# A change to a kernel

A Trainium2 kernel in Tile. Each change is traced through the code before it is run; then its result is given, and at the end why.

## The inputs

From the reference program:

~~~python
kernel_name = 'mk_recurrent_d1_jaxref_r4_6749d9'
~~~

The reference program's inputs, by name, type and shape:

~~~text
L0_attn_x: float32 [8, 512, 512]
L0_attn_Wq: float32 [512, 512]
L0_attn_bq: float32 [512]
L0_attn_Wk: float32 [512, 512]
L0_attn_bk: float32 [512]
L0_attn_Wv: float32 [512, 512]
L0_attn_bv: float32 [512]
L0_attn_Wo: float32 [512, 512]
L0_attn_bo: float32 [512]
L0_ffn_SU_ug: float32 [512]
L0_ffn_SU_dp: float32 [2048]
L0_ffn_Wscale_ug: float32 [4096]
L0_ffn_Wscale_dp: float32 [512]
L0_ffn_W_up: float32 [2048, 512]
L0_ffn_W_gate: float32 [2048, 512]
L0_ffn_W_down: float32 [512, 2048]
~~~

## The kernel

This version passes the check below.

~~~python
from contextlib import ExitStack, contextmanager
import concourse.bass as bass
import concourse.tile as tile
from concourse import mybir
from concourse.masks import make_identity
from concourse._compat import with_exitstack
F32 = mybir.dt.float32
AF = mybir.ActivationFunctionType
ALU = mybir.AluOpType
PSUM = bass.MemoryType.PSUM
DRAM = bass.MemoryType.DRAM
P1, P2, P7, P3, P4, P5, P6 = range(7)
@with_exitstack
def kernel_body(
    ctx: ExitStack,
    tc: tile.TileContext,
    x: bass.AP,
    wq_t: bass.AP,
    wk_t: bass.AP,
    wv_t: bass.AP,
    wo_t: bass.AP,
    wup_t: bass.AP,
    wgate_t: bass.AP,
    wdown_t: bass.AP,
    cols: bass.AP,
    bo: bass.AP,
    wscale_dp: bass.AP,
    out: bass.AP,
):
    nc = tc.nc
    P = 128
    B, L, D = x.shape
    FF = wup_t.shape[1]
    KD = D // P
    NT = L // P
    NF = FF // P
    NG = NF // 2
    NU = NG // 2
    H = L // 2
    EPS = 1e-5
    QSCALE = 32 ** -0.5
    const = ctx.enter_context(tc.tile_pool(name="const", bufs=1))
    xop = ctx.enter_context(tc.tile_pool(name="xop", bufs=1))
    hop = ctx.enter_context(tc.tile_pool(name="hop", bufs=2))
    wpool = ctx.enter_context(tc.tile_pool(name="wpool", bufs=4))
    xin = ctx.enter_context(tc.tile_pool(name="xin", bufs=1))
    t8 = ctx.enter_context(tc.tile_pool(name="t8", bufs=6))
    snap = ctx.enter_context(tc.tile_pool(name="snap", bufs=6))
    small = ctx.enter_context(tc.tile_pool(name="small", bufs=2))
    ps = ctx.enter_context(tc.tile_pool(name="ps", bufs=2, space=PSUM))
    dram = ctx.enter_context(tc.tile_pool(name="dram", bufs=1, space=DRAM))
    @contextmanager
    def background(behind=150):
        at = tc.cur_priority
        tc.cur_priority = at + behind
        yield
        tc.cur_priority = at
    cols_sb = const.tile([P, cols.shape[1]], F32, tag="cols", name="cols_sb")
    offs = {}
    at = 0
    for name, n in (
        ("bq", KD), ("bk", KD), ("bv", KD), ("su_ug", KD),
        ("su_dp", NF), ("w_up", NF), ("w_gate", NF),
    ):
        offs[name] = at
        at += n
    def col(name, i, n=1):
        return cols_sb[:, offs[name] + i : offs[name] + i + n]
    bo_c = const.tile([P, KD], F32, tag="bo_c", name="bo_c")
    wsc_c = const.tile([P, KD], F32, tag="wsc_c", name="wsc_c")
    ident = const.tile([P, P], F32, tag="ident", name="ident")
    had = const.tile([P, P], F32, tag="had", name="had")
    ones = const.tile([P, 1], F32, tag="ones", name="ones")
    su_ug = const.tile([P, KD], F32, tag="su_ug", name="su_ug")
    su_dp = const.tile([P, NF], F32, tag="su_dp", name="su_dp")
    def load_x(b, t=None, parts=1):
        if t is None:
            t = xin.tile([P, NT, D], F32, tag="x", name=f"x_{b}")
        n = NT // parts
        for i in range(0, NT, n):
            nc.sync.dma_start(
                t[:, i : i + n], x[b, i * P : (i + n) * P, :].rearrange("(n p) d -> p n d", p=P)
            )
        return t
    def layernorm(b, xt, parts=1):
        n = NT // parts
        for i in range(0, NT, n):
            mv = small.tile([P, n, 2], F32, tag="mv", name=f"mv_{b}_{i}")
            for t in range(n):
                st = small.tile([P, 6], F32, tag="st", name=f"st_{b}_{i}_{t}")
                nc.vector.bn_stats(st, xt[:, i + t, :])
                nc.vector.bn_aggr(mv[:, t, :], st)
            rstd = small.tile([P, n], F32, tag="rstd", name=f"rstd_{b}_{i}")
            nc.vector.tensor_scalar(rstd, mv[:, :, 1], EPS, None, ALU.add)
            nc.scalar.activation(rstd, rstd, AF.Sqrt)
            nc.vector.reciprocal(rstd, rstd)
            for t in range(n):
                nc.vector.tensor_scalar(
                    xt[:, i + t, :], xt[:, i + t, :], mv[:, t, 0:1], rstd[:, t : t + 1],
                    ALU.subtract, ALU.mult,
                )
    def transposed(b, xt, xo):
        s = b % 2
        for t in range(NT):
            pt = ps.tile([P, KD, P], F32, tag="t", name=f"pt_{b}_{t}")
            for c in range(KD):
                nc.tensor.transpose(pt[:, c, :], xt[:, t, c * P : (c + 1) * P], ident)
            q = 2 * (t // 2)
            o = xo[:, :, q : q + 2, t % 2 * P : t % 2 * P + P]
            if s == 0:
                nc.scalar.copy(o[:, P1 : P2 + 1], pt.rearrange("p (h j) t -> p h j t", h=2))
            else:
                b12, b22 = pt[:, 0:2], pt[:, 2:4]
                nc.scalar.copy(o[:, P3], b22)
                nc.vector.tensor_tensor(o[:, P5], b12, o[:, P1], ALU.subtract)
                nc.vector.tensor_tensor(o[:, P6], b22, o[:, P5], ALU.subtract)
                nc.vector.tensor_tensor(o[:, P7], o[:, P3], b12, ALU.subtract)
        if s == 1:
            o = xo[:, :, 0:4]
            nc.vector.tensor_tensor(o[:, P4], o[:, P2], o[:, P6], ALU.subtract)
    def inner_tokens(xo):
        nc.vector.tensor_tensor(xo[:, :, P5], xo[:, :, P7], xo[:, :, P1], ALU.subtract)
        nc.vector.tensor_tensor(xo[:, :, P6], xo[:, :, P3], xo[:, :, P5], ALU.subtract)
        nc.vector.tensor_tensor(xo[:, :, P4], xo[:, :, P2], xo[:, :, P6], ALU.subtract)
    def inner_t3(xo, factors):
        for i in factors:
            nc.vector.tensor_tensor(xo[:, i, P7], xo[:, i, P3], xo[:, i, P7], ALU.subtract)
    def encode_tokens(eng, o):
        eng.tensor_tensor(o[..., P5, :], o[..., P7, :], o[..., P1, :], ALU.subtract)
        eng.tensor_tensor(o[..., P6, :], o[..., P3, :], o[..., P5, :], ALU.subtract)
        eng.tensor_tensor(o[..., P4, :], o[..., P2, :], o[..., P6, :], ALU.subtract)
        eng.tensor_tensor(o[..., P7, :], o[..., P3, :], o[..., P7, :], ALU.subtract)
    def encode_weights(eng, w):
        eng.tensor_tensor(w[:, :, P5, :], w[:, :, P7, :], w[:, :, P4, :], ALU.add)
        eng.tensor_tensor(w[:, :, P6, :], w[:, :, P5, :], w[:, :, P1, :], ALU.subtract)
        eng.tensor_tensor(w[:, :, P3, :], w[:, :, P2, :], w[:, :, P6, :], ALU.subtract)
        eng.tensor_tensor(w[:, :, P7, :], w[:, :, P1, :], w[:, :, P7, :], ALU.subtract)
    kept = {}
    def new_w(name):
        return wpool.tile([P, 2, 7, P], F32, tag="w", name=f"w_{name}")
    def keep_w(name, w):
        d = dram.tile([P, 2 * 7 * P], F32, tag=f"d_{name}", name=f"d_{name}")
        nc.sync.dma_start(d, w.rearrange("p j s e -> p (j s e)"))
        kept[name] = d
        return w
    def stream_w(name):
        w = new_w(name)
        nc.sync.dma_start(w.rearrange("p j s e -> p (j s e)"), kept[name])
        return w
    def raw_w(name, src, n0, dn, step, c0, dc, eng):
        w = new_w(name)
        for a in range(2):
            tiles = src[:, c0 + a * dc : c0 + a * dc + P].rearrange("(n p) e -> p n e", p=P)
            for b in range(2):
                n = n0 + b * dn
                place = (P1, P2, P7, P4)[2 * a + b]
                nc.sync.dma_start(w[:, :, place, :], tiles[:, n : n + step + 1 : step])
        encode_weights(eng, w)
        return keep_w(name, w)
    def inner_w(u, i):
        w = xin.tile([P, 2, 7, P], F32, tag="x", name=f"w2_{u}_{i}")
        for lane, m in enumerate(("gate", "up")):
            for a in range(2):
                d = kept[f"{m}_{u + a * NU}"][:, :].rearrange("p (j s e) -> p j s e", j=2, s=7)
                place = (slice(P1, P2 + 1), slice(P7, P4 + 1, 2))[a]
                nc.sync.dma_start(w[:, lane, place, :], d[:, :, i, :])
        encode_weights(nc.vector, w)
        keep_w(f"gu_{u}_{i}", w)
    agenda = []
    now = [0, 0]
    def at(place, fn):
        agenda.append((now[0] + place, now[1], fn))
        now[1] += 1
    def advance(n):
        now[0] += n
        while agenda and min(agenda)[0] < now[0]:
            step = min(agenda, key=lambda e: e[:2])
            agenda.remove(step)
            step[2]()
    def drain():
        advance(max([0] + [e[0] + 1 - now[0] for e in agenda]))
    def bank(tag, name, n):
        return ps.tile([P, n, L // n], F32, tag=tag, bufs={"px": 3, "py": 1, "pz": 2}[tag], name=f"{tag}_{name}")
    def group(name, ws, rhs, dst, then, bias=(None, None), early=None, at_x=None, add=False, done=None):
        n = len(ws)
        u = n
        def product(p, i, first, ks=None):
            for k in ks or range(n):
                r = rhs(k, i)
                nc.tensor.matmul(
                    p.rearrange("p a t -> p (a t)") if len(r.shape) == 2 else p, ws[k][:, i, :], r,
                    start=(first and k == 0), stop=(k == n - 1), skip_group_check=True,
                )
        def snapshot(what, i):
            s = snap.tile([P, L], F32, tag="s", name=f"{what}_{name}")
            b = bias[min(i, 1)]
            p = px.rearrange("p a t -> p (a t)")
            if add:
                nc.vector.tensor_tensor(s, p, dst[i], ALU.add)
            elif b is None:
                nc.scalar.copy(s, p)
            else:
                nc.scalar.activation(s, p, AF.Identity, bias=b)
            return s
        def output(i, s, p):
            nc.vector.tensor_tensor(dst[i], s, p.rearrange("p a t -> p (a t)"), ALU.add)
            if done:
                done(i)
        px, py, pz = (bank(t, name, 2) for t in ("px", "py", "pz"))
        sums = {}
        def p1(ks=None):
            product(px, P1, True, ks)
            if ks is None or n - 1 in ks:
                sums["a"] = snapshot("sa", 0)
        def p2():
            product(py, P2, True)
            output(0, sums["a"], py)
        def p6():
            product(px, P6, False)
            sums["b"] = snapshot("sb", 1)
        def p7(ks=None):
            product(pz, P7, True, ks)
        def p5():
            product(px, P5, False)
            sums["c"] = snapshot("sc", 2)
            output(2, sums["c"], pz)
        def p3():
            product(px, P3, False)
            if at_x:
                at_x(px.rearrange("p a t -> p (a t)"))
        def p4():
            product(pz, P4, False)
            output(1, sums["b"], pz)
            if then:
                then(px.rearrange("p a t -> p (a t)"))
        if early:
            a, b = range(early), range(early, n)
            at(0, lambda: p1(a))
            at(u, lambda: p7(a))
            late = max([u] + [e[0] - now[0] for e in agenda])
            at(late, lambda: p1(b))
            at(late, lambda: p7(b))
            at(late, p6)
            at(late + u, p2)
            at(late + 2 * u, p5)
        else:
            at(0, p1)
            at(u, p2)
            at(3 * u, p6)
            at(5 * u, p7)
            at(6 * u, p5)
        at(9 * u, p3)
        at(11 * u, p4)
        advance(7 * u)
    def block_product(name, w, x, out, add, done):
        px, py, pz = (bank(t, name, 2) for t in ("px", "py", "pz"))
        sums = {}
        def product(p, i, first):
            for lane in range(2):
                nc.tensor.matmul(
                    p[:, lane], w[:, lane, i, :], x[:, i, :],
                    start=(first and lane == 0), stop=True, skip_group_check=True,
                )
        def read(what, m, q):
            s = snap.tile([P, 2, H], F32, tag="s", name=f"{what}_{name}")
            if add is None:
                nc.scalar.copy(s, px)
            else:
                nc.vector.tensor_tensor(s, px, add[:, m, :, q], ALU.add)
            return s
        def p1():
            product(px, P1, True)
            sums["a"] = read("sa", 0, 0)
        def p2():
            product(py, P2, True)
            nc.vector.tensor_tensor(out[:, 0, :, 0], sums["a"], py, ALU.add)
        def p7():
            product(pz, P7, True)
        def p6():
            product(px, P6, False)
            sums["b"] = read("sb", 1, 0)
        def p5():
            product(px, P5, False)
            sums["c"] = read("sc", 1, 1)
            nc.vector.tensor_tensor(out[:, 1, :, 1], sums["c"], pz, ALU.add)
        def p3():
            product(px, P3, False)
            if add is None:
                nc.scalar.copy(out[:, 0, :, 1], px)
            else:
                nc.vector.tensor_tensor(out[:, 0, :, 1], px, add[:, 0, :, 1], ALU.add)
        def p4():
            product(pz, P4, False)
            nc.vector.tensor_tensor(out[:, 1, :, 0], sums["b"], pz, ALU.add)
            if done:
                done()
        for place, fn in ((0, p1), (2, p2), (3, p7), (4, p6), (8, p5), (12, p3), (13, p4)):
            at(place, fn)
        advance(7)
    def x_rhs(xo):
        return lambda k, i: xo[:, i, k : k + 3 : 2, :]
    def attention(p, xo, get_w, between):
        co = hop.tile([P, 2, 7, L], F32, tag="h", name=f"co_{p}")
        n = iter(range(6))
        def project(m, g, then):
            w = get_w(m, g)
            r = t8.tile([P, 2, 2, L], F32, tag="t", name=f"{m}_{p}_{g}")
            b = (col("b" + m, g), col("b" + m, g + 2))
            def whole(px):
                nc.scalar.activation(r[:, 0, 1], px, AF.Identity, bias=b[0])
                then(r)
            group(
                f"{m}_{p}_{g}", [w[:, 0], w[:, 1]], x_rhs(xo),
                (r[:, 0, 0], r[:, 1, 0], r[:, 1, 1]), whole, b,
            )
            between(next(n))
        def elu_plus_one(r, name):
            neg = t8.tile([P, 2, 2, L], F32, tag="t", name=f"neg_{name}")
            for h in range(2):
                nc.vector.tensor_scalar(neg[:, h], r[:, h], 0.0, None, ALU.min)
                nc.scalar.activation(neg[:, h], neg[:, h], AF.Exp)
                nc.vector.scalar_tensor_tensor(r[:, h], r[:, h], 0.0, neg[:, h], ALU.max, ALU.add)
        def heads(g):
            phi = {}
            def with_k(k):
                phi["k"] = k
                elu_plus_one(k, f"k_{p}_{g}")
            def with_v(v):
                k = phi["k"]
                for h in range(2):
                    nc.gpsimd.tensor_tensor(v[:, h], v[:, h], k[:, h], ALU.mult)
                    for s in range(2):
                        nc.vector.tensor_tensor_scan(
                            k[:, h, s], ones.to_broadcast([P, L]), v[:, h, s], 0.0, ALU.mult, ALU.add
                        )
            def with_q(q):
                k = phi["k"]
                elu_plus_one(q, f"q_{p}_{g}")
                for h in range(2):
                    nc.vector.scalar_tensor_tensor(
                        co[:, g, h : h + 3 : 2, :], k[:, h], QSCALE, q[:, h], ALU.mult, ALU.mult
                    )
                encode_tokens(nc.gpsimd, co[:, g])
            project("k", g, with_k)
            project("v", g, with_v)
            project("q", g, with_q)
        for g in range(2):
            heads(g)
        return co
    def put_by(name, t):
        d = dram.tile([P, 4 * L], F32, tag=f"d_{name}", name=f"d_{name}")
        nc.sync.dma_start(d, t.rearrange("p o s t -> p (o s t)"))
        kept[name] = d
    def fetch(name):
        t = t8.tile([P, 2, 2, L], F32, tag="t", name=name)
        nc.sync.dma_start(t.rearrange("p o s t -> p (o s t)"), kept[name])
        return t
    def project_out(p, co, get_w):
        def out_tiles(g):
            w = get_w("o", g)
            b = (bo_c[:, g : g + 1], bo_c[:, g + 2 : g + 3])
            r = t8.tile([P, 2, 2, L], F32, tag="t", name=f"o_{p}_{g}")
            def whole(px):
                nc.scalar.activation(r[:, 0, 1], px, AF.Identity, bias=b[0])
                put_by(f"s_{p}_{g}", r)
            group(
                f"o_{p}_{g}", [w[:, 0], w[:, 1]], lambda k, i: co[:, k, i, :],
                (r[:, 0, 0], r[:, 1, 0], r[:, 1, 1]), whole, b,
            )
        for g in range(2):
            out_tiles(g)
    def hidden(p, f, xo, ho, get_w):
        w = get_w("gate", f)
        g = t8.tile([P, 2, 2, L], F32, tag="t", name=f"g_{p}_{f}")
        def with_gate(px):
            nc.scalar.activation(g[:, 0, 0], g[:, 0, 0], AF.Silu, scale=col("w_gate", f))
            nc.scalar.activation(g[:, 0, 1], px, AF.Silu, scale=col("w_gate", f))
            nc.scalar.activation(g[:, 1], g[:, 1], AF.Silu, scale=col("w_gate", f + NG))
        group(
            f"gate_{p}_{f}", [w[:, 0], w[:, 1]], x_rhs(xo),
            (g[:, 0, 0], g[:, 1, 0], g[:, 1, 1]), with_gate,
        )
        w = get_w("up", f)
        r = t8.tile([P, 2, 2, L], F32, tag="t", name=f"u_{p}_{f}")
        def with_up(px):
            nc.gpsimd.tensor_tensor(ho[:, P1], g[:, 0, 0], r[:, 0, 0], ALU.mult)
            nc.vector.tensor_tensor(ho[:, P7], g[:, 0, 1], px, ALU.mult)
            nc.gpsimd.tensor_tensor(ho[:, P2 : P3 + 1 : 2], g[:, 1], r[:, 1], ALU.mult)
            encode_tokens(nc.gpsimd, ho)
        group(
            f"up_{p}_{f}", [w[:, 0], w[:, 1]], x_rhs(xo),
            (r[:, 0, 0], r[:, 1, 0], r[:, 1, 1]), with_up,
        )
    def hidden_unit(p, u, xo, ho, get_w, last):
        def new(name):
            return t8.tile([P, 2, 2, 2, H], F32, tag="t", name=f"{name}_{p}_{u}")
        def outer(i, out, add=None, done=None):
            w = get_w("gu", (u, i))
            block_product(f"gu_{p}_{u}_{i}", w, xo[:, i], out, add, done)
        def whole(t, lane):
            return t[:, :, lane].rearrange("p m q t -> p m (q t)")
        def sub(eng, c, a, b):
            eng.tensor_tensor(ho[:, :, c], ho[:, :, a], ho[:, :, b], ALU.subtract)
        def gated(t, a, s, eng):
            g = whole(t, 0)
            for m in range(2):
                nc.scalar.activation(g[:, m], g[:, m], AF.Silu, scale=col("w_gate", u + m * NU + a * NG))
            eng.tensor_tensor(ho[:, :, (P1, P7, P2, P3)[2 * a + s]], g, whole(t, 1), ALU.mult)
        eng = nc.vector if last else nc.gpsimd
        ra, rv, ru1 = new("a"), new("v"), new("u1")
        rest = {}
        def with_u1():
            rest["u3"] = r = new("u3")
            for m in range(2):
                nc.gpsimd.tensor_tensor(r[:, m], ru1[:, m], rv[:, m], ALU.add)
        def with_r():
            for m in range(2):
                nc.gpsimd.tensor_tensor(rv[:, m], rv[:, m], rr[:, m], ALU.add)
            gated(rv, 1, 1, nc.gpsimd)
        def with_c12():
            gated(rest["u3"], 0, 1, eng)
            sub(eng, P5, P7, P1)
            sub(eng, P6, P3, P5)
            sub(eng, P7, P3, P7)
        def with_c21():
            gated(ru1, 1, 0, eng)
            sub(eng, P4, P2, P6)
        outer(P1, ra)
        outer(P5, rv)
        outer(P6, ru1, ra, with_u1)
        outer(P2, ra, ra, lambda: gated(ra, 0, 0, nc.gpsimd))
        rr = new("r")
        outer(P7, rr, ru1, with_r)
        while "u3" not in rest:
            advance(1)
        outer(P3, rest["u3"], rest["u3"], with_c12)
        outer(P4, ru1, rr, with_c21)
    def down(p, half, hos, get_w, ds, ss):
        def out_tiles(g):
            ws = [get_w("down", (g, 2 * half + k)) for k in range(2)]
            wl = [ws[k // 2][:, k % 2] for k in range(4)]
            places = ((0, 0), (1, 0), (1, 1))
            eng = (nc.gpsimd, nc.vector)[g]
            if half:
                d, r = ds[g], ss[g]
            else:
                d = t8.tile([P, 2, 2, L], F32, tag="t", name=f"dn_{p}_{g}")
            def gated(o, s):
                nc.scalar.activation(
                    d[:, o, s], d[:, o, s], AF.Silu, scale=wsc_c[:, g + 2 * o : g + 2 * o + 1]
                )
                eng.tensor_tensor(r[:, o, s], r[:, o, s], d[:, o, s], ALU.mult)
            def at_x(px):
                if half == 0:
                    nc.scalar.copy(d[:, 0, 1], px)
                else:
                    nc.vector.tensor_tensor(d[:, 0, 1], d[:, 0, 1], px, ALU.add)
                    gated(0, 1)
            group(
                f"dn_{p}_{half}_{g}", wl, lambda k, i: hos[k // 2][:, k % 2, i, :],
                [d[:, o, s] for o, s in places],
                None if half else (lambda px: put_by(f"d_{p}_{g}", d)),
                early=(None if g else 3 if p == 0 else 2), at_x=at_x, add=(half == 1),
                done=(lambda i: gated(*places[i])) if half else None,
            )
        for g in range(2):
            out_tiles(g)
    def load_y(p, s):
        y = t8.tile([P, NT, D], F32, tag="t", name=f"y_{p}_{s}")
        nc.sync.dma_start(y, x[2 * p + s].rearrange("(n p) d -> p n d", p=P))
        return y
    def finish(p, ss, ys):
        for s in (1, 0):
            for t in range(NT):
                y = ys[s][:, t]
                pt = ps.tile([P, KD, P], F32, tag="t", name=f"po_{p}_{s}_{t}")
                for o in range(KD):
                    nc.tensor.transpose(pt[:, o, :], ss[o % 2][:, o // 2, s, t * P : (t + 1) * P], ident)
                nc.vector.tensor_tensor(y, y, pt.rearrange("p o t -> p (o t)"), ALU.add)
                nc.sync.dma_start(out[2 * p + s, t * P : (t + 1) * P, :], y)
    def butterfly(eng, dst, src, h):
        s = src.rearrange("p (a t h) e -> p a t (h e)", t=2, h=h)
        d = dst.rearrange("p (a t h) e -> p a t (h e)", t=2, h=h)
        eng.tensor_tensor(d[:, :, 0], s[:, :, 0], s[:, :, 1], ALU.add)
        eng.tensor_tensor(d[:, :, 1], s[:, :, 0], s[:, :, 1], ALU.subtract)
    def folded_w(name, src, f):
        rs = t8.tile([P, 2, KD, 2 * P], F32, tag="t", name=f"r_{name}_{f}")
        r, r2 = rs[:, 0], rs[:, 1]
        for a in range(2):
            c0 = (a * NG + f) * P
            nc.sync.dma_start(
                r[:, :, a * P : (a + 1) * P], src[:, c0 : c0 + P].rearrange("(c p) e -> p c e", p=P)
            )
        butterfly(nc.vector, r2, r, 2)
        butterfly(nc.vector, r, r2, 1)
        w = new_w(f"{name}_{f}")
        for b in range(2):
            p = ps.tile([P, 2, 2, P], F32, tag="t", name=f"pw_{name}_{f}_{b}")
            tc.keep_in_program_order(
                nc.tensor.matmul(
                    p.rearrange("p j a e -> p (j a e)"), had,
                    r[:, 2 * b : 2 * b + 2].rearrange("p c e -> p (c e)"), start=True, stop=True,
                )
            )
            for j in range(2):
                place = (slice(P1, P7 + 1, 2), slice(P2, P4 + 1, 3))[b]
                nc.scalar.activation(
                    w[:, j, place, :], p[:, j], AF.Copy, scale=su_ug[:, 2 * b + j : 2 * b + j + 1]
                )
        encode_weights(nc.vector, w)
        return keep_w(f"{name}_{f}", w)
    wd_f = dram.tile([FF, D], F32, tag="wd_f", name="wd_f")
    def butterflies_down(o, rs):
        r, r2 = rs[:, o % 2], rs[:, 2]
        nc.sync.dma_start(r, wdown_t[:, o * P : (o + 1) * P].rearrange("(c p) e -> p c e", p=P))
        butterfly(nc.vector, r2, r, 8)
        butterfly(nc.vector, r, r2, 4)
        butterfly(nc.vector, r2, r, 2)
        butterfly(nc.vector, r, r2, 1)
        return r
    def fold_down(o, r):
        for a in range(NF // 4):
            p = ps.tile([P, 4, P], F32, tag="t", name=f"pwd_{o}_{a}")
            tc.keep_in_program_order(
                nc.tensor.matmul(
                    p.rearrange("p c e -> p (c e)"), had,
                    r[:, 4 * a : 4 * a + 4].rearrange("p c e -> p (c e)"), start=True, stop=True,
                )
            )
            for c in range(4):
                nc.scalar.activation(
                    r[:, 4 * a + c], p[:, c], AF.Copy, scale=su_dp[:, 4 * a + c : 4 * a + c + 1]
                )
        nc.sync.dma_start(wd_f[:, o * P : (o + 1) * P].rearrange("(c p) e -> p c e", p=P), r)
    sources = {"q": wq_t, "k": wk_t, "v": wv_t, "o": wo_t}
    def first_w(m, g):
        if m == "gate":
            return folded_w(m, wgate_t, g)
        if m == "up":
            return folded_w(m, wup_t, g)
        if m == "down":
            og, u = g
            return raw_w(f"down_{og}_{u}", wd_f, u, NG, NU, og * P, 2 * P, nc.vector)
        return raw_w(f"{m}_{g}", sources[m], 0, 2, 1, g * P, 2 * P, nc.gpsimd)
    def later_w(m, g):
        return stream_w(f"{m}_{g}" if m in ("q", "k", "v", "o") else f"{m}_{g[0]}_{g[1]}")
    queue = []
    for p in range(B // 2):
        queue += [(p, m, g) for g in range(2) for m in ("k", "v", "q")]
        for u in range(NU):
            if p == 0:
                queue += [(p, m, f) for f in (u, u + NU) for m in ("gate", "up")]
            else:
                queue += [(p, "gu", (u, i)) for i in (P1, P5, P6, P2, P7, P3, P4)]
            if u == 0:
                queue += [(p, "o", 0), (p, "o", 1)]
            if u % 2:
                queue += [(p, "down", (g, u - 1 + k)) for g in range(2) for k in range(2)]
    later = len([key for key in queue if key[0]])
    ahead = []
    def ask(n):
        while queue and len(ahead) < n:
            p, m, g = queue.pop(0)
            ahead.append(((m, g), (first_w if p == 0 else later_w)(m, g)))
    def get_w(m, g):
        ask(3 if m == "down" or len(queue) < later else 2)
        key, w = ahead.pop(0)
        assert key == (m, g), (key, m, g)
        return w
    xs = [
        load_x(b, hop.tile([P, 2, 7, D], F32, tag="h", name=f"x_{b}")[:, 0, :NT], parts=2)
        for b in range(2)
    ]
    nc.scalar.dma_start(cols_sb, cols)
    nc.scalar.dma_start(bo_c, bo.rearrange("(c p) -> p c", p=P))
    nc.scalar.dma_start(wsc_c, wscale_dp.rearrange("(c p) -> p c", p=P))
    make_identity(nc, ident)
    had2 = const.tile([P, P], F32, tag="had2", name="had2")
    src = ident
    for i in range(7):
        dst = had if i % 2 == 0 else had2
        s = src.rearrange("p (a t h) -> p a t h", t=2, h=1 << i)
        d = dst.rearrange("p (a t h) -> p a t h", t=2, h=1 << i)
        nc.gpsimd.tensor_tensor(d[:, :, 0, :], s[:, :, 0, :], s[:, :, 1, :], ALU.add)
        nc.gpsimd.tensor_tensor(d[:, :, 1, :], s[:, :, 0, :], s[:, :, 1, :], ALU.subtract)
        src = dst
    xo = xop.tile([P, 7, 7, H], F32, tag="xo", name="xo_0")
    for b in range(2):
        layernorm(b, xs[b], parts=2)
        transposed(b, xs[b], xo)
    nc.vector.memset(ones, 1.0)
    nc.vector.tensor_scalar(su_ug, col("su_ug", 0, KD), D ** -0.5, None, ALU.mult)
    nc.vector.tensor_tensor(su_dp, col("su_dp", 0, NF), col("w_up", 0, NF), ALU.mult)
    nc.vector.tensor_scalar(wsc_c, wsc_c, FF ** -0.5, None, ALU.mult)
    rs = hop.tile([P, 3, NF, P], F32, tag="h", name="rd")
    rd = {}
    jobs = []
    def prepare(n):
        while jobs and n:
            with background():
                inner_w(*jobs.pop(0))
            n -= 1
    def between(p, n):
        if p == 0:
            if 2 <= n:
                fold_down(n - 2, rd[n - 2])
            if 1 <= n < 5:
                with background():
                    rd[n - 1] = butterflies_down(n - 1, rs)
        else:
            prepare(3)
    for p in range(B // 2):
        if p:
            with background():
                inner_tokens(xo)
        co = attention(p, xo, get_w, lambda n: between(p, n))
        if p:
            inner_t3(xo, (P1, P5, P6, P2, P7))
            at(9, lambda: inner_t3(xo, (P3, P4)))
        more = p + 1 < B // 2
        hos = []
        for u in range(NU):
            ho = hop.tile([P, 2, 7, L], F32, tag="h", name=f"ho_{p}_{u}")
            hos.append(ho)
            if p == 0:
                for m in range(2):
                    hidden(p, u + m * NU, xo, ho[:, m], get_w)
                    prepare(4)
                    if u == 0 and m:
                        project_out(p, co, get_w)
                jobs += [(u, i) for i in (P1, P5, P6, P2, P7, P3, P4)]
            else:
                hidden_unit(p, u, xo, ho, get_w, u % 2 == 1)
                if u == 0:
                    project_out(p, co, get_w)
            if more and u == 2:
                xs = [load_x(2 * p + 2), load_x(2 * p + 3)]
                for s in range(2):
                    layernorm(2 * p + 2 + s, xs[s])
            if u == 1:
                down(p, 0, hos, get_w, None, None)
                hos = []
        if more:
            xo = xop.tile([P, 7, 7, H], F32, tag="xo", name=f"xo_{p + 1}")
            for s in range(2):
                transposed(2 * p + 2 + s, xs[s], xo)
        ds, ss = [], []
        for g in range(2):
            ds.append(fetch(f"d_{p}_{g}"))
            ss.append(fetch(f"s_{p}_{g}"))
        ys = {s: load_y(p, s) for s in (1, 0)}
        down(p, 1, hos, get_w, ds, ss)
        drain()
        finish(p, ss, ys)
_OUT = (8, 512, 512)
def kernel(**inputs):
    import numpy as np
    import concourse.bacc as bacc
    from concourse.bass_utils import run_bass_kernel_spmd
    a = {k[3:]: np.asarray(v) for k, v in inputs.items()}
    def columns(v):
        return v.reshape(-1, 128).T
    laid = {
        "x": a["attn_x"],
        "wq_t": a["attn_Wq"].T,
        "wk_t": a["attn_Wk"].T,
        "wv_t": a["attn_Wv"].T,
        "wo_t": a["attn_Wo"].T,
        "wup_t": a["ffn_W_up"].T,
        "wgate_t": a["ffn_W_gate"].T,
        "wdown_t": a["ffn_W_down"].T,
        "cols": np.concatenate(
            [
                columns(a[n])
                for n in (
                    "attn_bq", "attn_bk", "attn_bv", "ffn_SU_ug", "ffn_SU_dp", "ffn_Wscale_ug",
                )
            ],
            axis=1,
        ),
        "bo": a["attn_bo"],
        "wscale_dp": a["ffn_Wscale_dp"],
    }
    nc = bacc.Bacc("TRN2", target_bir_lowering=False, num_devices=1)
    arrays, args = {}, []
    for name, v in laid.items():
        v = np.ascontiguousarray(v)
        arrays[f"in_{name}_dram"] = v
        args.append(
            nc.dram_tensor(f"in_{name}_dram", v.shape, mybir.dt.from_np(v.dtype), kind="ExternalInput").ap()
        )
    args.append(nc.dram_tensor("out_0_dram", _OUT, F32, kind="ExternalOutput").ap())
    with tile.TileContext(nc) as tc:
        kernel_body(tc, *args)
    r = run_bass_kernel_spmd(nc, [arrays], core_ids=[0])
    return r.results[0]["out_0_dram"]
~~~

## The check

Each version is built for the chip and then run in the instruction-level simulator with its race detector on. The run must end, and the outputs must be finite and agree with the reference within bounds. A version can fail by a data race, a semaphore race, a deadlock, NaN or inf, wrong values, a read of memory that it has not written, or a refusal by the build. The simulator fills memory that was never written with NaN and refuses most reads of bytes that still belong to an earlier tile. Tile gives a tile its slot at its first write; tiles of one tag take their slots in the order in which the code first writes them, while other ready work may be reordered; a deadlock over slots is found when the kernel is built.

## Change 1, to the kernel above

~~~diff
--- before.py
+++ after.py
@@ -75,7 +75,8 @@
     su_dp = const.tile([P, NF], F32, tag="su_dp", name="su_dp")
     def load_x(b, t=None, parts=1):
         if t is None:
-            t = xin.tile([P, NT, D], F32, tag="x", name=f"x_{b}")
+            t = xin.tile([P, 3, 7, P], F32, tag="x", name=f"x_{b}")
+            t = t.rearrange("p c s e -> p (c s e)")[:, : NT * D].rearrange("p (n d) -> p n d", n=NT)
         n = NT // parts
         for i in range(0, NT, n):
             nc.sync.dma_start(
@@ -136,6 +137,7 @@
         eng.tensor_tensor(w[:, :, P3, :], w[:, :, P2, :], w[:, :, P6, :], ALU.subtract)
         eng.tensor_tensor(w[:, :, P7, :], w[:, :, P1, :], w[:, :, P7, :], ALU.subtract)
     kept = {}
+    inner = {}
     def new_w(name):
         return wpool.tile([P, 2, 7, P], F32, tag="w", name=f"w_{name}")
     def keep_w(name, w):
@@ -145,9 +147,13 @@
         return w
     def stream_w(name):
         w = new_w(name)
-        nc.sync.dma_start(w.rearrange("p j s e -> p (j s e)"), kept[name])
+        if isinstance(name, tuple):
+            u, i = name
+            nc.sync.dma_start(w, inner[u][:, i])
+        else:
+            nc.sync.dma_start(w.rearrange("p j s e -> p (j s e)"), kept[name])
         return w
-    def raw_w(name, src, n0, dn, step, c0, dc, eng):
+    def raw_w(name, src, n0, dn, step, c0, dc):
         w = new_w(name)
         for a in range(2):
             tiles = src[:, c0 + a * dc : c0 + a * dc + P].rearrange("(n p) e -> p n e", p=P)
@@ -155,17 +161,28 @@
                 n = n0 + b * dn
                 place = (P1, P2, P7, P4)[2 * a + b]
                 nc.sync.dma_start(w[:, :, place, :], tiles[:, n : n + step + 1 : step])
-        encode_weights(eng, w)
-        return keep_w(name, w)
-    def inner_w(u, i):
-        w = xin.tile([P, 2, 7, P], F32, tag="x", name=f"w2_{u}_{i}")
-        for lane, m in enumerate(("gate", "up")):
-            for a in range(2):
-                d = kept[f"{m}_{u + a * NU}"][:, :].rearrange("p (j s e) -> p j s e", j=2, s=7)
-                place = (slice(P1, P2 + 1), slice(P7, P4 + 1, 2))[a]
-                nc.sync.dma_start(w[:, lane, place, :], d[:, :, i, :])
-        encode_weights(nc.vector, w)
-        keep_w(f"gu_{u}_{i}", w)
+        return w
+    def inner_w(m, u, w0, w1):
+        if u not in inner:
+            inner[u] = dram.tile([P, 7, 2, 7, P], F32, tag=f"d_gu_{u}", name=f"d_gu_{u}")
+        d = inner[u][:, :, ("gate", "up").index(m)]
+        def store(c, t):
+            nc.sync.dma_start(d[:, :, c, :], t)
+        store(P1, w0[:, 0])
+        store(P2, w0[:, 1])
+        store(P4, w1[:, 1])
+        t = xin.tile([P, 3, 7, P], F32, tag="x", name=f"s_{m}_{u}")
+        nc.vector.tensor_tensor(t[:, 0], w1[:, 0], w1[:, 1], ALU.add)
+        store(P5, t[:, 0])
+        nc.vector.tensor_tensor(t[:, 1], t[:, 0], w0[:, 0], ALU.subtract)
+        store(P6, t[:, 1])
+        nc.vector.tensor_tensor(t[:, 2], w0[:, 1], t[:, 1], ALU.subtract)
+        store(P3, t[:, 2])
+        def s3():
+            with background():
+                nc.vector.tensor_tensor(t[:, 0], w0[:, 0], w1[:, 0], ALU.subtract)
+                store(P7, t[:, 0])
+        at(7, s3)
     agenda = []
     now = [0, 0]
     def at(place, fn):
@@ -252,6 +269,7 @@
         at(9 * u, p3)
         at(11 * u, p4)
         advance(7 * u)
+        between()
     def block_product(name, w, x, out, add, done):
         px, py, pz = (bank(t, name, 2) for t in ("px", "py", "pz"))
         sums = {}
@@ -299,9 +317,8 @@
         advance(7)
     def x_rhs(xo):
         return lambda k, i: xo[:, i, k : k + 3 : 2, :]
-    def attention(p, xo, get_w, between):
+    def attention(p, xo, get_w):
         co = hop.tile([P, 2, 7, L], F32, tag="h", name=f"co_{p}")
-        n = iter(range(6))
         def project(m, g, then):
             w = get_w(m, g)
             r = t8.tile([P, 2, 2, L], F32, tag="t", name=f"{m}_{p}_{g}")
@@ -313,13 +330,12 @@
                 f"{m}_{p}_{g}", [w[:, 0], w[:, 1]], x_rhs(xo),
                 (r[:, 0, 0], r[:, 1, 0], r[:, 1, 1]), whole, b,
             )
-            between(next(n))
         def elu_plus_one(r, name):
             neg = t8.tile([P, 2, 2, L], F32, tag="t", name=f"neg_{name}")
             for h in range(2):
-                nc.vector.tensor_scalar(neg[:, h], r[:, h], 0.0, None, ALU.min)
-                nc.scalar.activation(neg[:, h], neg[:, h], AF.Exp)
-                nc.vector.scalar_tensor_tensor(r[:, h], r[:, h], 0.0, neg[:, h], ALU.max, ALU.add)
+                nc.scalar.activation(neg[:, h], r[:, h], AF.Relu, scale=-1.0)
+                nc.scalar.activation(neg[:, h], neg[:, h], AF.Exp, scale=-1.0)
+                nc.vector.scalar_tensor_tensor(r[:, h], r[:, h], 1.0, neg[:, h], ALU.add, ALU.max)
         def heads(g):
             phi = {}
             def with_k(k):
@@ -369,7 +385,7 @@
             )
         for g in range(2):
             out_tiles(g)
-    def hidden(p, f, xo, ho, get_w):
+    def gate(p, f, xo, get_w):
         w = get_w("gate", f)
         g = t8.tile([P, 2, 2, L], F32, tag="t", name=f"g_{p}_{f}")
         def with_gate(px):
@@ -380,6 +396,8 @@
             f"gate_{p}_{f}", [w[:, 0], w[:, 1]], x_rhs(xo),
             (g[:, 0, 0], g[:, 1, 0], g[:, 1, 1]), with_gate,
         )
+        return g
+    def up(p, f, g, xo, ho, get_w):
         w = get_w("up", f)
         r = t8.tile([P, 2, 2, L], F32, tag="t", name=f"u_{p}_{f}")
         def with_up(px):
@@ -484,31 +502,38 @@
         eng.tensor_tensor(d[:, :, 0], s[:, :, 0], s[:, :, 1], ALU.add)
         eng.tensor_tensor(d[:, :, 1], s[:, :, 0], s[:, :, 1], ALU.subtract)
     def folded_w(name, src, f):
-        rs = t8.tile([P, 2, KD, 2 * P], F32, tag="t", name=f"r_{name}_{f}")
-        r, r2 = rs[:, 0], rs[:, 1]
-        for a in range(2):
-            c0 = (a * NG + f) * P
-            nc.sync.dma_start(
-                r[:, :, a * P : (a + 1) * P], src[:, c0 : c0 + P].rearrange("(c p) e -> p c e", p=P)
-            )
-        butterfly(nc.vector, r2, r, 2)
-        butterfly(nc.vector, r, r2, 1)
-        w = new_w(f"{name}_{f}")
-        for b in range(2):
-            p = ps.tile([P, 2, 2, P], F32, tag="t", name=f"pw_{name}_{f}_{b}")
-            tc.keep_in_program_order(
-                nc.tensor.matmul(
-                    p.rearrange("p j a e -> p (j a e)"), had,
-                    r[:, 2 * b : 2 * b + 2].rearrange("p c e -> p (c e)"), start=True, stop=True,
+        w = raw_w(f"{name}_{f}", src, 0, 2, 1, f * P, NG * P)
+        places = (slice(P1, P7 + 1, 2), slice(P2, P4 + 1, 3))
+        rs = []
+        def butterflies():
+            t = t8.tile([P, 2, 2, 2, 2, P], F32, tag="t", name=f"r_{name}_{f}")
+            r2, r = t[:, 0], t[:, 1]
+            rs.append(r)
+            a, b = (w[:, :, place, :] for place in places)
+            nc.vector.tensor_tensor(r2[:, 0], a, b, ALU.add)
+            nc.vector.tensor_tensor(r2[:, 1], a, b, ALU.subtract)
+            nc.vector.tensor_tensor(r[:, :, 0], r2[:, :, 0], r2[:, :, 1], ALU.add)
+            nc.vector.tensor_tensor(r[:, :, 1], r2[:, :, 0], r2[:, :, 1], ALU.subtract)
+        def fold():
+            for b in range(2):
+                p = ps.tile([P, 2, 2, P], F32, tag="t", name=f"pw_{name}_{f}_{b}")
+                tc.keep_in_program_order(
+                    nc.tensor.matmul(
+                        p.rearrange("p j a e -> p (j a e)"), had,
+                        rs[0][:, b].rearrange("p j a e -> p (j a e)"), start=True, stop=True,
+                    )
                 )
-            )
-            for j in range(2):
-                place = (slice(P1, P7 + 1, 2), slice(P2, P4 + 1, 3))[b]
-                nc.scalar.activation(
-                    w[:, j, place, :], p[:, j], AF.Copy, scale=su_ug[:, 2 * b + j : 2 * b + j + 1]
-                )
-        encode_weights(nc.vector, w)
-        return keep_w(f"{name}_{f}", w)
+                for j in range(2):
+                    nc.scalar.activation(
+                        w[:, j, places[b], :], p[:, j], AF.Copy, scale=su_ug[:, 2 * b + j : 2 * b + j + 1]
+                    )
+            encode_weights(nc.vector, w)
+            folded[name, f] = w
+            if f >= NU:
+                with background():
+                    inner_w(name, f - NU, folded[name, f - NU], w)
+        return w, [(10, butterflies), (5, fold)]
+    folded = {}
     wd_f = dram.tile([FF, D], F32, tag="wd_f", name="wd_f")
     def butterflies_down(o, rs):
         r, r2 = rs[:, o % 2], rs[:, 2]
@@ -540,32 +565,51 @@
             return folded_w(m, wup_t, g)
         if m == "down":
             og, u = g
-            return raw_w(f"down_{og}_{u}", wd_f, u, NG, NU, og * P, 2 * P, nc.vector)
-        return raw_w(f"{m}_{g}", sources[m], 0, 2, 1, g * P, 2 * P, nc.gpsimd)
+            name, eng = f"down_{og}_{u}", nc.vector
+            w = raw_w(name, wd_f, u, NG, NU, og * P, 2 * P)
+        else:
+            name, eng = f"{m}_{g}", nc.gpsimd
+            w = raw_w(name, sources[m], 0, 2, 1, g * P, 2 * P)
+        def encode():
+            encode_weights(eng, w)
+            keep_w(name, w)
+        return w, [(5, encode)]
     def later_w(m, g):
-        return stream_w(f"{m}_{g}" if m in ("q", "k", "v", "o") else f"{m}_{g[0]}_{g[1]}")
+        if m == "gu":
+            return stream_w(g), []
+        return stream_w(f"down_{g[0]}_{g[1]}" if m == "down" else f"{m}_{g}"), []
     queue = []
     for p in range(B // 2):
         queue += [(p, m, g) for g in range(2) for m in ("k", "v", "q")]
         for u in range(NU):
             if p == 0:
-                queue += [(p, m, f) for f in (u, u + NU) for m in ("gate", "up")]
+                queue += [(p, m, f) for m in ("gate", "up") for f in (u, u + NU)]
             else:
                 queue += [(p, "gu", (u, i)) for i in (P1, P5, P6, P2, P7, P3, P4)]
             if u == 0:
-                queue += [(p, "o", 0), (p, "o", 1)]
+                at_o = len(queue) - (3 if p == 0 else 0)
+                queue[at_o:at_o] = [(p, "o", 0), (p, "o", 1)]
             if u % 2:
                 queue += [(p, "down", (g, u - 1 + k)) for g in range(2) for k in range(2)]
-    later = len([key for key in queue if key[0]])
     ahead = []
+    last = {}
     def ask(n):
         while queue and len(ahead) < n:
             p, m, g = queue.pop(0)
-            ahead.append(((m, g), (first_w if p == 0 else later_w)(m, g)))
+            w, steps = (first_w if p == 0 else later_w)(m, g)
+            ahead.append(((m, g), w, steps))
     def get_w(m, g):
-        ask(3 if m == "down" or len(queue) < later else 2)
-        key, w = ahead.pop(0)
+        ask(3)
+        key, w, steps = ahead.pop(0)
         assert key == (m, g), (key, m, g)
+        while steps:
+            steps.pop(0)[1]()
+        for i, (key, _, steps) in enumerate(ahead):
+            left = 1 + (i > 0 and key[0] != "down")
+            while steps and len(steps) >= left:
+                place, step = steps.pop(0)
+                last[key] = max(now[0] + place, last.get(key, 0) + 4)
+                at(last[key] - now[0], step)
         return w
     xs = [
         load_x(b, hop.tile([P, 2, 7, D], F32, tag="h", name=f"x_{b}")[:, 0, :NT], parts=2)
@@ -594,49 +638,47 @@
     nc.vector.tensor_scalar(wsc_c, wsc_c, FF ** -0.5, None, ALU.mult)
     rs = hop.tile([P, 3, NF, P], F32, tag="h", name="rd")
     rd = {}
-    jobs = []
-    def prepare(n):
-        while jobs and n:
+    groups = [0]
+    def between():
+        n = groups[0]
+        groups[0] += 1
+        if n % 3 == 2 and n // 3 < 4:
+            fold_down(n // 3, rd[n // 3])
+        if n % 3 == 0 and n // 3 < 4:
             with background():
-                inner_w(*jobs.pop(0))
-            n -= 1
-    def between(p, n):
-        if p == 0:
-            if 2 <= n:
-                fold_down(n - 2, rd[n - 2])
-            if 1 <= n < 5:
-                with background():
-                    rd[n - 1] = butterflies_down(n - 1, rs)
-        else:
-            prepare(3)
+                rd[n // 3] = butterflies_down(n // 3, rs)
     for p in range(B // 2):
         if p:
             with background():
                 inner_tokens(xo)
-        co = attention(p, xo, get_w, lambda n: between(p, n))
+        co = attention(p, xo, get_w)
         if p:
             inner_t3(xo, (P1, P5, P6, P2, P7))
             at(9, lambda: inner_t3(xo, (P3, P4)))
         more = p + 1 < B // 2
         hos = []
+        def next_x():
+            xs = [load_x(2 * p + 2), load_x(2 * p + 3)]
+            for s in range(2):
+                layernorm(2 * p + 2 + s, xs[s])
+            return xs
         for u in range(NU):
-            ho = hop.tile([P, 2, 7, L], F32, tag="h", name=f"ho_{p}_{u}")
-            hos.append(ho)
             if p == 0:
+                gs = [gate(p, u, xo, get_w)]
+                if u == 0:
+                    project_out(p, co, get_w)
+                gs.append(gate(p, u + NU, xo, get_w))
+                ho = hop.tile([P, 2, 7, L], F32, tag="h", name=f"ho_{p}_{u}")
                 for m in range(2):
-                    hidden(p, u + m * NU, xo, ho[:, m], get_w)
-                    prepare(4)
-                    if u == 0 and m:
-                        project_out(p, co, get_w)
-                jobs += [(u, i) for i in (P1, P5, P6, P2, P7, P3, P4)]
+                    up(p, u + m * NU, gs[m], xo, ho[:, m], get_w)
             else:
+                ho = hop.tile([P, 2, 7, L], F32, tag="h", name=f"ho_{p}_{u}")
                 hidden_unit(p, u, xo, ho, get_w, u % 2 == 1)
                 if u == 0:
                     project_out(p, co, get_w)
-            if more and u == 2:
-                xs = [load_x(2 * p + 2), load_x(2 * p + 3)]
-                for s in range(2):
-                    layernorm(2 * p + 2 + s, xs[s])
+            hos.append(ho)
+            if more and u == (2 if p else 3):
+                xs = next_x()
             if u == 1:
                 down(p, 0, hos, get_w, None, None)
                 hos = []
~~~

### Trace

**1. Hunks.** FF is taken as 2048, so NF=16, NG=8, NU=4, KD=NT=4 (the shape of `rd`, `[P,3,NF,P]` sharing tag "h" with 7168 floats, is consistent with it).
- `load_x`: tag "x" grows to [P,3,7,P] and is viewed as [P,4,512].
- `inner`, `stream_w`, `inner_w`: the gu weights go to a DRAM tile per u, computed from live SBUF weights.
- `raw_w`: no longer encodes.
- `group`: calls `between()`.
- `elu_plus_one`: new formula.
- `hidden` is split into `gate` and `up`.
- `folded_w`: raw load, then steps `butterflies` and `fold`.
- queue order, `ask`, `get_w`: steps are placed on the agenda.
- main loop: fold_down schedule, `next_x`, ho created later.

**2. Space.** Tag "x" goes from 8192 to 3·7·128·4 = 10752 bytes. Sum per partition: hop 57344, xo 50176, w 4·7168 = 28672, x 10752, t8 6·8192 = 49152, snap 6·2048 = 12288, which is 208384. Const, rounded to 32 bytes: 256+32+32+3·512+32+32+64 = 1984. Small: 192. Total 210560 against 224 KiB − 16 KiB, about 208 KiB. It fits by about 2,300 bytes. The view takes 2048 of 2688 floats, in bounds.

**3. Is the folded weight the same matrix?** `raw_w(..., 0, 2, 1, f*P, NG*P)` puts chunk c=2b+j, column half a, at `w[:, j, (P1,P2,P7,P4)[2a+b]]`. `places[0]` is indices 0,2 (P1,P7, b=0); `places[1]` is 1,4 (P2,P4, b=1). `r2[:,0]=a+b`, `r2[:,1]=a-b` is the old h=2 butterfly; the next pair works over j, the old h=1. Shapes are [P,2,2,P] on each side. The matmul takes `rs[0][:, b]`, 512 columns, one bank, and the scale index 2b+j is unchanged. The values agree.

**4. Is the inner encoding the same?** The old code had P1=w0_0, P2=w0_1, P7=w1_0, P4=w1_1; then P5=P7+P4, P6=P5−P1, P3=P2−P6, P7=P1−P7. The new code stores w0_0, w0_1, w1_1, then w1_0+w1_1, minus w0_0, w0_1 minus that, and w0_0−w1_0. All seven places are written for both lanes, each [P,7,P]. `inner[u][:, i]` is [P,2,7,P], the shape of `w`. The rewrite of `t[:, 0]` after `store(P5, ...)` is a write after a read within a tile, which Tile orders.

Does every `s3` run before a gu read? The last, for up_7: its fold is placed by `get_w` for up_3 and runs in that group's advance, so s3 lands at place 7 of up_7, inside `advance(14)`. The first gu is asked for only in p=1. Closed.

**5. elu.** Relu(−r) then Exp with scale −1 gives exp(min(r,0)). max(r+1, that) is r+1 for r>0, and exp(r) for r<0 since exp(r) ≥ r+1. Equal.

**6. Are weights encoded before use?** At `get_w(up_1)` down00, and at `get_w(up_5)` down01, is second in ahead; both have `left`=1 because key[0] is "down", so each encode runs at +5 inside that group. At down00, (1,0) is set for +5; at down01, (1,1) likewise; both run within g=0's advance of 28. So p7 of the early path at place 4 reads encoded P7. For others, `while steps: steps.pop(0)[1]()` covers the first call, and position i=0 runs the last step one group ahead at +5, below 14. For gate2: butterflies at T+10 and fold at T+14 in g=1 of down, inside 28. gate6: butterflies T+10, fold during gate2. Closed by these places.

**7. Does wd_f exist before the down loads?** `between` counts groups: butterflies after 0,3,6,9, folds after 2,5,8,11. Groups 6..11 are gate0,o0,o1,gate4,up0,up4. The first down load is asked for at up_1 (group 14). All four folds precede it. `rd` uses halves o%2, each folded before reuse.

**8. Slots of hop (2).** Order of first writes: x_0, x_1, rd, co_0, ho_0_0, ho_0_1. ho_0_0 is first written at up_4's place 8; co_0 ended with o_1's p4. Even if it had to take rd's slot, fold_down(3) needs no ho, and `px` has three banks, so up_4's traced products proceed. No cycle.

**9. Slots of wpool (4), the tightest place.** After up_5 come d00,d01,d10,d11, filling four slots, and gate2 is fifth. d00 and d01 are last read by g=0's p4, at S+44 = T+16. The fold matmul of gate2 is traced at T+14 and now needs gate2 loaded. Would `tc.keep_in_program_order` hold p4 behind that fold? If it bound every later PE instruction, this would be a cycle. Its definition is not printed and the Trainium skill does not say. The before-version offers evidence about it: there gate2 and up2 were folded at T, up2's first fold needed a "t" bank freed by gate2's Copy into `w`, and that `w` needed d00 released by p4 at T+16, traced later. A strict two-sided order would have locked that build, which passes. So later matmuls can go ahead of a waiting fold, and then p4 frees d00, gate2 loads, and the fold follows.

For u=0, gate0 must live until s3 of gate4, while up0 and up4 follow. o_0 and o_1 are released on their own; s3 needs only gate0, gate4 and the x slot. No dependence on up0 arises. For u=2: up2 waits for d10 (p4 at gate2+16), while its fold comes at gate6+5, later. u=3 takes slots freed at +8. No cycle.

**10. Slots of t8 (6) and x (1).** With r_gate_2 and r_gate_6 waiting for p4 of down, p4's target dn_0_0 was first written earlier, and dn_0_1 at T+4. During gate4 the live tiles are g_0, o_1, r_up_0, g_4, r_up_4: five. In u=1, during gate1: u_4, g_4, g_1, r_gate_5, r_up_1, all but g_1 ending without a later tile. For x: s_gate_u, s_up_u, then x_2, x_3 via `next_x` after up_7, by which time s3 is traced. x_3 waits for transposes of x_2 only.

**11. Queue keys.** `at_o = len(queue) - 3` puts o after gate0, matching `gate(0)`, `project_out`, `gate(4)`, up0, up4. For p>0, o follows the seven gu. `later_w` names match `keep_w` names for k, v, q, o, down; gate and up are no longer read by name.

**12. Forecast.** Arithmetic, order and space close. The riskiest new access is the retained read of w0 in `s3`, closed by `at(7, s3)` running inside the next group's advance; the residual doubt is a slot deadlock around step 9. A pass is expected.

Verdict before the run: it passes the check (chance of passing: 77 in 100).

### Result

The version passed the check. It also gave the right result on a Trainium2 chip.

## Why change 1 passed

A near version deadlocked:

~~~text
DeadlockException: Deadlock detected!
Tile s34_gate_0_745 (needed by I-751, InstTensorTensor from kernel.py::180) is waiting for a slot of tag 'x' of pool 'xin' (bufs=1); all of that tag's slots are held by s12_gate_0_744.
Tile w_gate_1_863 (needed by I-864, InstDMACopy from kernel.py::162) is waiting for a slot of tag 'w' of pool 'wpool' (bufs=4); all of that tag's slots are held by w_gate_0_476, w_gate_4_664, w_up_0_710, w_up_4_801.
If the tiles on a line above must be live at the same time, raise bufs= for their tag or give some of them another tag.
  line 732, in kernel: with tile.TileContext(nc) as tc:
~~~

From that version to this one:

~~~diff
--- before.py
+++ after.py
@@ -76,5 +76,6 @@
     def load_x(b, t=None, parts=1):
         if t is None:
-            t = xin.tile([P, NT, D], F32, tag="x", name=f"x_{b}")
+            t = xin.tile([P, 3, 7, P], F32, tag="x", name=f"x_{b}")
+            t = t.rearrange("p c s e -> p (c s e)")[:, : NT * D].rearrange("p (n d) -> p n d", n=NT)
         n = NT // parts
         for i in range(0, NT, n):
@@ -171,14 +172,16 @@
         store(P2, w0[:, 1])
         store(P4, w1[:, 1])
-        a = xin.tile([P, 2, 7, P], F32, tag="x", name=f"s12_{m}_{u}")
-        b = xin.tile([P, 2, 7, P], F32, tag="x", name=f"s34_{m}_{u}")
-        nc.vector.tensor_tensor(a[:, 0], w1[:, 0], w1[:, 1], ALU.add)
-        nc.vector.tensor_tensor(a[:, 1], a[:, 0], w0[:, 0], ALU.subtract)
-        store(P5, a[:, 0])
-        nc.vector.tensor_tensor(b[:, 1], w0[:, 1], a[:, 1], ALU.subtract)
-        store(P6, a[:, 1])
-        nc.vector.tensor_tensor(b[:, 0], w0[:, 0], w1[:, 0], ALU.subtract)
-        store(P3, b[:, 1])
-        store(P7, b[:, 0])
+        t = xin.tile([P, 3, 7, P], F32, tag="x", name=f"s_{m}_{u}")
+        nc.vector.tensor_tensor(t[:, 0], w1[:, 0], w1[:, 1], ALU.add)
+        store(P5, t[:, 0])
+        nc.vector.tensor_tensor(t[:, 1], t[:, 0], w0[:, 0], ALU.subtract)
+        store(P6, t[:, 1])
+        nc.vector.tensor_tensor(t[:, 2], w0[:, 1], t[:, 1], ALU.subtract)
+        store(P3, t[:, 2])
+        def s3():
+            with background():
+                nc.vector.tensor_tensor(t[:, 0], w0[:, 0], w1[:, 0], ALU.subtract)
+                store(P7, t[:, 0])
+        at(7, s3)
     agenda = []
     now = [0, 0]
~~~

The place most easily broken is the `xin` pool, whose tag "x" has one slot. In the near version, `nc.vector.tensor_tensor(b[:, 1], w0[:, 1], a[:, 1], ALU.subtract)` writes `b` and reads `a`. It needs the slot held by `a`, and `a` cannot be released before this very instruction, one of its readers, has run; the later `store(P6, a[:, 1])` reads it too. The message names that pair: `s34_gate_0_745` waits while `s12_gate_0_744` holds the slot. By the hunk's line numbers, the waiting instruction it names, at line 180, is the write of `b[:, 0]`, which reads nothing of `a`; it needs the same slot, and `a` still cannot be released until the write of `b[:, 1]` has read it. The second line, on tag 'w', is likely a consequence: `w0` and `w1` of gate 0 and 4 still have readers in the stalled block, so `w_gate_1_863` finds four slots held.

The deciding rule, from the message and the check's slot rule, is that an instruction writing a tile that still waits for a slot must not read the tile holding the tag's only slot.

This version allocates one `t` of `[P, 3, 7, P]` and keeps all sums in its slabs. P7 reuses `t[:, 0]` after `store(P5, t[:, 0])`, an ordering within one tile rather than a slot wait. The next tile of the tag reads nothing of `t`. Whether `at(7, s3)` is needed for correctness is not run. The passing kernel before had one tile per `inner_w` too.

The trace in hindsight. The deciding ones are 4, which reads the rewrite of `t[:, 0]` as an order within one tile, and 10, which lists the users of the single x slot. Neither says why two tiles there would lock, and step 12 names the retained `w0` as the riskiest access instead. The byte sum recounts: 208384 + 1984 + 192 = 210560, leaving about 2,300; group 14 and S+44 = T+16 hold too. Step 1 assumed FF = 2048, which the printed shape of `L0_ffn_W_up`, [2048, 512], gives. Step 9 inferred `tc.keep_in_program_order` from the earlier version, as its body is not printed; the pass settles that this build does not lock.

To carry over. When scratch tiles share a tag with one slot, check whether any write of a later tile reads an earlier one of that tag; merging both into slabs of one tile removes that cycle if the bytes still fit.
